# A change to a kernel

A Trainium2 kernel in raw Bass. Each change is traced through the code before it is run; then its result is given, and at the end why.

## The inputs

From the reference program:

~~~python
kernel_name = 'mk_conv_seq_d2_conv_nhwc512_r4_d6e3ec'
~~~

The reference program's inputs, by name, type and shape:

~~~text
x: float32 [8, 32, 32, 128]
L0_conv_ln_scale: float32 [128]
L0_conv_ln_bias: float32 [128]
L0_conv_w_qkv: float32 [128, 384]
L0_conv_b_qkv: float32 [384]
L0_conv_w_out: float32 [128, 128]
L0_conv_b_out: float32 [128]
L1_conv_Win: float32 [128, 128]
L1_conv_b_in: float32 [128]
L1_conv_Wq: float32 [128, 128]
L1_conv_Wk: float32 [128, 128]
L1_conv_Wv: float32 [128, 128]
L1_conv_g1: float32 [128]
L1_conv_be1: float32 [128]
L1_conv_g2: float32 [128]
L1_conv_be2: float32 [128]
L1_conv_Wf1: float32 [128, 256]
L1_conv_bf1: float32 [256]
L1_conv_Wf2: float32 [256, 128]
L1_conv_bf2: float32 [128]
L1_conv_Wout: float32 [128, 128]
L1_conv_bout: float32 [128]
~~~

## The kernel

This version passes the check below. Parts that the changes do not touch are left out, as marked.

~~~python
# ... lines 1 to 5 stand in the diff
T = SIDE * SIDE
TILES = T // P
HALF = 512
HEADS, HD = 8, 16
PAIRS = HEADS // 2
PARTS = 3
ROWS1 = PARTS * 2 * HD
MROW = PARTS * HD
STEPS = PAIRS * TILES
POOL = 4
GRID = SIDE // POOL
POS = GRID * GRID
TOPK = 16
FF = 2 * C
SCALE = HD ** -0.5
SAFE_SQUARES = 60 / SCALE * 2 / 1.02
# ... lines 22 to 61 stand in the diff
    fp32, f32r, bf16, i32 = mybir.dt.float32, mybir.dt.float32r, mybir.dt.bfloat16, mybir.dt.int32
    ALU = mybir.AluOpType
    ACT = mybir.ActivationFunctionType
    AX = mybir.AxisListType
# ... lines 66 to 69 left out
    with ExitStack() as ctx:
        def sb(name, shape, dt=fp32):
            return ctx.enter_context(nc.sbuf_tensor(name, shape, dt))
        def sem(name):
            return ctx.enter_context(nc.semaphore(name))
        wqkv_s, wo_s, win_s = sb("wqkv_s", [P, 3 * C]), sb("wo_s", [P, C]), sb("win_s", [P, C])
        wq1_s, wkv1_s, wf1_s = sb("wq1_s", [P, C]), sb("wkv1_s", [P, 2 * C]), sb("wf1_s", [P, FF])
        wk3 = sb("wk3", [P, PAIRS, PARTS, 2 * HD])
        wf2_s, wout_s = sb("wf2_s", [P, 2, C]), sb("wout_s", [P, C])
        cols = sb("cols", [P, 12])
        LNS, LNB, BQ, BK, G1, BE1, G2, BE2, BO, BF2 = (cols[:, i:i + 1] for i in (0, 1, 2, 3, 4, 5, 6, 7, 10, 11))
# ... lines 81 to 84 left out
        w2o = sb("w2o", [P, 2, C])
# ... lines 86 to 92 left out
        X, xn = sb("X", [P, TILES, C]), sb("xn", [P, TILES, C])
        xhT, xnT = sb("xhT", [P, T]), sb("xnT", [P, T])
        squares, head_mask_b = sb("squares", [P, 2, T], bf16), sb("head_mask_b", [P, 32], bf16)
        peak, prow, flag = sb("peak", [P, 1]), sb("prow", [1, 256]), sb("flag", [1, 1], i32)
        st0, ln0 = sb("st0", [P, TILES, 6]), [sb(f"ln0_{i}", [P, 8, TILES]) for i in range(2)]
        tokx_new, tokx = sb("tokx_new", [P, TILES, C]), sb("tokx", [P, TILES, C])
# ... lines 99 to 107 left out
        tok, tT, q1T = sb("tok", [P, TILES, C]), sb("tT", [P, T]), sb("q1T", [P, T])
        hT, that = sb("hT", [P, 2, T]), sb("that", [P, TILES, C])
        st1, ln1 = sb("st1", [P, TILES, 6]), sb("ln1", [P, 8, TILES])
# ... lines 111 to 123 left out
        E2T = hT[:, 1, :]
        Qt = q1h[:, 0:HALF].rearrange("p (j q) -> p j q", j=PAIRS)
        tok2T, tok2 = Y[:, :, :].rearrange("p t c -> p (t c)"), E2[:, :, :].rearrange("p (t g) k -> p t (g k)", t=TILES)
        k_ones = Y[0:1, :, :].rearrange("o t c -> o (t c)")
        S = ctx.enter_context(nc.psum_tensor("S", [P, 2, T], fp32))
        O = ctx.enter_context(nc.psum_tensor("O", [P, HALF], fp32))
        A = ctx.enter_context(nc.psum_tensor("A", [P, HALF], fp32))
        BC = [ctx.enter_context(nc.psum_tensor(f"BC{i}", [P, HALF], fp32)) for i in range(2)]
# ... lines 132 to 143 left out
        b_filled = [sem("b_filled"), sem("c_filled")]
        b_drained = [sem("b_drained"), sem("c_drained")]
        ln0_ready, xn_ready, that_ready = sem("ln0_ready"), sem("xn_ready"), sem("that_ready")
        before_done = sem("before_done")
        att_done = sem("att_done")
        after_done = sem("after_done")
# ... lines 150 to 153 left out
        stack_in = [sem(f"stack_in{j}") for j in range(PAIRS)]
# ... lines 155 to 173 left out
        def b_after(n, k):
            return b_turn_of[n, k] + 1
# ... lines 176 to 181 left out
        def wait_for_flag(eng, n):
            if n == 0:
                eng.wait_ge(first_dve, FIRST_FLAG)
            else:
                eng.wait_ge(a_drained, a_after(n, "flag", 0))
        block = ctx.enter_context(nc.Block())
        @block.sync
        def _(sp):
            def load_x(n):
                if n > 0:
                    sp.wait_ge(xn_ready, n)
                sp.dma_start(X[:, :, :], x_v[n]).then_inc(x_in, 16)
            def stack(n, j):
                if n > 0:
                    sp.wait_ge(scores_ready, 2 * STEPS * (n - 1) + 2 * TILES * (j + 1))
# ... lines 197 to 223 left out
            def stack1(n):
                for part, q in enumerate((q1h, q1h, q1l)):
                    if part == 0:
                        for h in range(2):
                            sp.wait_ge(b_drained[h], b_after(n, K_Q1 + h))
# ... lines 229 to 234 left out
            def attn_out(n, j):
                if j == 0 and n > 0:
                    for h in range(2):
                        sp.wait_ge(b_drained[h], b_after(n - 1, K_TOK + h))
                sp.wait_ge(on_ready, PAIRS * n + j + 1)
# ... lines 240 to 243 left out
            def store(n):
                for h in range(2):
                    sp.wait_ge(b_drained[h], b_after(n, K_OUT + h))
# ... lines 247 to 249 left out
            for group, loads in (
# ... lines 251 to 255 left out
                for dst, src in loads:
                    sp.dma_start(dst, src).then_inc(group, 16)
# ... lines 258 to 268 left out
            for dst, src in ((wq1_s[:, :], Wq), (wkv1_s[:, 0:C], Wk), (wkv1_s[:, C:2 * C], Wv), (wf1_s[:, :], Wf1),
# ... lines 270 to 272 left out
                sp.dma_start(dst, src).then_inc(weights_in, 16)
# ... lines 274 to 303 left out
            sp.wait_ge(out_done, 2 * 16 * IMAGES)
        @block.gpsimd
        def _(pool):
# ... lines 307 to 309 left out
            def step(n, ins):
                ins.then_inc(consts, 1)
                pool.wait_ge(consts, n)
# ... lines 313 to 327 left out
            def normalise(n):
                wait(ln0_ready, n + 1)
                if n == 1:
                    wait(first_filled, 2)
                else:
                    wait(a_filled, a_after(n - 1, "xn", 1))
                ln = ln0[n % 2]
                for t in range(TILES):
                    ins = pool.tensor_scalar(xn[:, t, :], X[:, t, :], ln[:, 0, t:t + 1], ln[:, 1, t:t + 1],
                                             ALU.subtract, ALU.mult)
                ins.then_inc(xn_ready, 1)
            def place_v(n, j):
                if n == 0:
                    wait(first_dve, 6)
                else:
                    wait(a_drained, a_after(n, "v", 1))
                    wait(pv_done, STEPS * (n - 1) + TILES * (j + 1))
# ... lines 345 to 347 left out
            def means_share(n):
                wait(fold_added, 3)
                wait(ln0_ready, n + 1)
                if n > 0:
                    wait(tokx_moved, n)
                for t in range(TILES):
                    ins = pool.tensor_scalar(tokx_new[:, t, :], win_sum[:, :], ln0[n % 2][:, 0, t:t + 1], None, ALU.mult)
                ins.then_inc(means_ready, 1)
            def square(n):
                wait(a_drained, a_after(n, "k", 1))
                for i, part in enumerate((qh, kh)):
                    ins = pool.tensor_tensor(squares[:, i, :], part[:, :].bitcast(fp32), part[:, :].bitcast(fp32), ALU.mult)
                ins.then_inc(squares_ready, 1)
            def q1_rest(n):
                for h in range(2):
                    wait(b_drained[h], b_after(n, K_Q1 + h))
# ... lines 364 to 369 left out
            def image(n):
                if n > 0:
                    place_v(n, 3)
                    wait(b_drained[1], b_after(n - 1, K_TOK + 1))
                    wait(a_drained, a_after(n, "tokx", 1))
# ... lines 375 to 386 left out
                if n + 2 < IMAGES:
                    normalise(n + 2)
                if n + 1 < IMAGES:
                    for j in range(3):
                        place_v(n + 1, j)
            for n in range(IMAGES):
                image(n)
            q1_rest(IMAGES - 1)
        @block.tensor
        def _(pe):
            def b_turn(n, k):
                if b_turn_of[n, k] > 0:
                    pe.wait_ge(b_drained[k % 2], b_turn_of[n, k])
                return BC[k % 2], b_filled[k % 2]
            def b_ready(n, k):
                pe.wait_ge(b_drained[k % 2], b_after(n, k))
            def a_turn(n, use, i):
                if a_turn_of[n, use, i] > 0:
                    pe.wait_ge(a_drained, a_turn_of[n, use, i])
            def sums_of_squares(bank, filled):
                for i in range(2):
                    for h in range(2):
                        r = 32 * (2 * i + h)
                        mm = pe.matmul(bank[r:r + 32, :], head_mask_b[:, :], squares[:, i, h * HALF:(h + 1) * HALF],
# ... lines 411 to 418 stand in the diff
                        mm = pe.transpose(A[:, t * P:(t + 1) * P], xn[:, 4 * h + t, :], ident[:, :])
                    mm.then_inc(a_filled, 1)
                if s in AT_Q + AT_K:
                    c, h = (0, AT_Q.index(s)) if s in AT_Q else (C, AT_K.index(s))
                    a_turn(n, "k" if c else "q", h)
                    pe.matmul(A[:, :], wqkv_s[:, c:c + C], half(xnT, h), start=True, stop=True).then_inc(a_filled, 1)
                if s in AT_V:
                    a_turn(n, "v", AT_V.index(s))
                    by_token(A, a_filled, [(xnT, wqkv_s[:, 2 * C:3 * C])], AT_V.index(s))
                if s in AT_TOKX:
                    a_turn(n, "tokx", AT_TOKX.index(s))
                    by_token(A, a_filled, [(xhT, win_s[:, :])], AT_TOKX.index(s))
                if s == AT_BOUND:
                    pe.wait_ge(squares_ready, n)
                    a_turn(n, "bound", 0)
                    sums_of_squares(A, a_filled)
                if s == AT_FLAG:
                    a_turn(n, "flag", 0)
                    pe.transpose(A[0:1, 0:P], peak[:, :], ident[:, :]).then_inc(a_filled, 1)
            def row_maxima(n):
                for j in range(PAIRS):
                    pe.wait_ge(stack_in[j], 32 + 16 * STACK_DMAS * (n + 1))
                if n > 0:
                    pe.wait_ge(probs_ready, 2 * STEPS * n)
                pe.sem_inc(pe_passed, 1)
                with pe.Fori(0, TILES) as t:
                    pe.wait_ge(tile_copied, TILES * n + t + 1)
                    for h in range(HEADS):
                        pe.wait_ge(max_drained, MAX_TILES * n + HEADS * t + h + 1)
                        r = 64 * (h % 2)
                        for c in range(2):
                            mm = pe.matmul(S[:, h % 2, c * HALF:(c + 1) * HALF], Qt[r:r + MROW, h // 2, :],
                                           Ks[r:r + MROW, h // 2, c * HALF:(c + 1) * HALF], start=True, stop=True)
                        mm.then_inc(max_filled, 1)
# ... lines 453 to 457 left out
            def scores(n, s, c):
# ... lines 459 to 464 left out
                for a in range(2):
                    head = slice(64 * a, 64 * a + MROW + 1)
                    mm = pe.matmul(S[:, c, a * HALF:(a + 1) * HALF], Ks[head, j, kb * P:(kb + 1) * P],
                                   Qs[head, j, c * HALF:(c + 1) * HALF], start=True, stop=True)
                mm.then_inc(scores_ready, 1)
            def weighted(n, s):
                j, kb = s // TILES, s % TILES
                pe.wait_ge(probs_ready, 2 * STEPS * n + 2 * s + 2)
                if kb == 0:
                    pe.wait_ge(va_ready, PAIRS * n + j + 1)
                    if n > 0 or j > 0:
                        pe.wait_ge(o_turned, PAIRS * n + j)
                for a in range(2):
                    for c in range(2):
                        r = 32 * (2 * a + c)
                        mm = pe.matmul(O[r:r + 32, :], Va[:, kb, 2 * j + a, :], Pr[:, (STEPS * n + s) % 3, c, a * HALF:(a + 1) * HALF],
                                       start=(kb == 0), stop=(kb == TILES - 1))
                mm.then_inc(pv_done, 1)
            def turn4(bank, filled, src, h):
                for t in range(4):
                    mm = pe.transpose(bank[:, t * P:(t + 1) * P], src[:, 4 * h + t, :], ident[:, :])
                mm.then_inc(filled, 1)
            def by_token(bank, filled, pairs, h):
                for t in range(4):
                    c = (4 * h + t) * P
                    for i, (lhs, w) in enumerate(pairs):
                        mm = pe.matmul(bank[:, t * P:(t + 1) * P], lhs[:, c:c + P], w, start=(i == 0),
# ... lines 492 to 512 stand in the diff
                        mm = pe.matmul(bank[0:ROWS1, j * POS:(j + 1) * POS], wk3[:, j, :, :].rearrange("p a b -> p (a b)"),
                                       pooled[:, :], start=True, stop=True)
                    mm.then_inc(filled, 1)
# ... lines 516 to 522 stand in the diff
                        pe.wait_ge(q1_stacked, 16 * STACK1_DMAS * (n + 1))
                    for h in range(2):
# ... lines 525 to 588 stand in the diff
            pe.wait_ge(consts, 2)
            for _ in range(WAKE):
                pe.matmul(FIRST[4][:, 0:P], ident[:, :], ident[:, :], start=True, stop=True)
            for h in range(2):
                pe.wait_ge(xn_ready if h else half_xn, 1)
                turn4(FIRST[6 + h], first_filled, xn, h)
# ... lines 595 to 601 left out
            pe.transpose(BC[0][:, 0:P], wo_s[:, :], ident[:, :])
            pe.transpose(BC[0][:, P:2 * P], wf2_s[:, 0, :], ident[:, :])
            pe.transpose(BC[0][:, 2 * P:3 * P], wf2_s[:, 1, :], ident[:, :]).then_inc(folded, 1)
# ... lines 605 to 607 left out
            pe.matmul(BC[1][:, 0:C], wT[:, 0, :], win_s[:, :], start=True, stop=True)
            pe.matmul(BC[1][:, C:2 * C], wT[:, 1, :], wout_s[:, :], start=True, stop=True)
            pe.matmul(BC[1][:, 2 * C:3 * C], wT[:, 2, :], wout_s[:, :], start=True, stop=True).then_inc(folded, 1)
            pe.matmul(BC[0][:, 0:C], vecB[:, 0, :], win_s[:, :], start=True, stop=True)
            pe.matmul(BC[0][:, C:2 * C], vecB[:, 1, :], wout_s[:, :], start=True, stop=True)
            pe.wait_ge(vsetup, 1)
            pe.matmul(BC[0][:, 2 * C:3 * C], all_ones[:, :], win_s[:, :], start=True, stop=True).then_inc(folded, 1)
# ... lines 615 to 623 left out
            def image(n):
                wait_for_flag(pe, n)
                pe.sem_inc(pe_passed, 1)
                with pe.If(pe.value_load(flag[0:1, 0:1], min_val=0, max_val=HEADS) > 0):
# ... lines 628 to 631 left out
                for s in range(STEPS):
# ... lines 633 to 637 left out
                    if n > 0:
                        before_tasks(n, STEPS + s)
                    if n + 1 < IMAGES:
                        before_tasks(n + 1, s)
                    if n > 1:
                        after_tasks(n - 2, STEPS + s)
                    if n > 0:
                        after_tasks(n - 1, s)
                weighted(n, STEPS - 2)
                weighted(n, STEPS - 1)
            image(0)
            pe.wait_ge(weights_in, 16 * WEIGHT_DMAS)
            pe.wait_ge(first_dve, FIRST_DVE)
            for n in range(1, IMAGES):
                image(n)
            for s in range(AFTER_END):
                for _ in range(WARM.get(s, 0)):
                    for a in range(2):
                        head = slice(64 * a, 64 * a + MROW + 1)
                        pe.matmul(S[:, 0, a * HALF:(a + 1) * HALF], Ks[head, 0, 0:P], Qs[head, 0, 0:HALF], start=True, stop=True)
                after_tasks(IMAGES - 2, STEPS + s)
                after_tasks(IMAGES - 1, s)
        @block.scalar
        def _(act):
            def drain_b(n, k):
                act.wait_ge(b_filled[k % 2], b_after(n, k))
                return BC[k % 2], b_drained[k % 2]
            def exps(n, s, c):
                g = STEPS * n + s
                act.wait_ge(scores_ready, 2 * g + c + 1)
                if c == 0 and g > 2:
# ... lines 669 to 705 stand in the diff
                        act.activation(hT[:, f, :], hT[:, f, :], ACT.Gelu).then_inc(gelu_ready, 1)
            act.wait_ge(fold_in, 16 * FOLD_DMAS)
# ... lines 708 to 720 left out
            act.activation(wT[:, :, :].rearrange("p a c -> p (a c)"), BC[0][:, 0:3 * P], ACT.Copy).then_inc(fold_copied, 1)
            for i, part in enumerate((qh, kh)):
                if i == 1:
                    act.wait_ge(folded, 2)
                    act.activation(wow[:, :], BC[1][:, 0:C], ACT.Copy)
                    act.activation(w2o[:, :, :].rearrange("p a c -> p (a c)"), BC[1][:, C:3 * C], ACT.Copy).then_inc(fold_copied, 1)
# ... lines 727 to 729 left out
            def image(n):
                for s in range(STEPS):
                    exps(n, s, 0)
                    exps(n, s, 1)
                    if n + 1 < IMAGES:
                        before_tasks(n + 1, s)
                    if n > 1:
                        after_tasks(n - 2, STEPS + s)
                    if n > 0:
                        after_tasks(n - 1, s)
            image(0)
            act.wait_ge(weights_in, 16 * WEIGHT_DMAS)
            for n in range(1, IMAGES):
                image(n)
            for s in range(AFTER_END):
                after_tasks(IMAGES - 2, STEPS + s)
                after_tasks(IMAGES - 1, s)
        @block.vector
        def _(dve):
            def step(own, ins):
                ins.then_inc(own[0], 1)
                own[2] += 1
                dve.wait_ge(own[0], own[1] + own[2])
            def drain_a(n, use, i):
                dve.wait_ge(a_filled, a_after(n, use, i))
# ... lines 755 to 764 stand in the diff
                dve.tensor_tensor(v, v_e, v_o, ALU.add)
                step(own, dve.tensor_tensor(d, m_e, m_o, ALU.subtract))
                dve.tensor_scalar(mean, mean, 0.5, None, ALU.mult)
                dve.tensor_scalar(v, v, 1.0 / C, eps, ALU.mult, ALU.add)
                step(own, dve.scalar_tensor_tensor(out=w, in0=d, scalar=0.25, in1=d, op0=ALU.mult, op1=ALU.mult))
                step(own, dve.tensor_tensor(v, v, w, ALU.add))
                dve.tensor_scalar(w, v, -0.5, None, ALU.mult)
                step(own, dve.tensor_scalar(y.bitcast(i32), v.bitcast(i32), -0.5, RSQRT_MAGIC, ALU.mult, ALU.add))
                for k in range(3):
                    step(own, dve.tensor_tensor(g, y, y, ALU.mult))
                    step(own, dve.tensor_tensor(d, g, w, ALU.mult))
                    ins = dve.scalar_tensor_tensor(out=y, in0=d, scalar=1.5, in1=y, op0=ALU.add, op1=ALU.mult)
                    if k < 2:
                        step(own, ins)
                if deviation:
                    step(own, ins)
                    ins = dve.tensor_tensor(ln[:, 6, :], v, y, ALU.mult)
                ins.then_inc(ready, 1)
            def drain_tokx(bank, ln, h):
                for i in range(4):
                    t = 4 * h + i
                    ins = dve.scalar_tensor_tensor(out=tokx_new[:, t, :], in0=bank[:, i * C:(i + 1) * C],
                                                   scalar=ln[:, 6, t:t + 1], in1=tokx_new[:, t, :], op0=ALU.mult, op1=ALU.add)
                return ins
# ... lines 789 to 796 left out
            def bound(own, row):
# ... lines 798 to 803 left out
                return dve.tensor_scalar(flag[:, :], prow[:, 224:225], SAFE_SQUARES, None, ALU.is_gt)
            def before_tasks(n, s):
                if s in AT_Q + AT_K:
                    h = AT_Q.index(s) if s in AT_Q else AT_K.index(s)
                    if s == AT_Q[0]:
                        for j in range(PAIRS):
                            dve.wait_ge(stack_in[j], 32 + 16 * STACK_DMAS * n)
                    drain_a(n, "k" if s in AT_K else "q", h)
                    drain_qk(own_before, A[:, :], s in AT_K, h).then_inc(a_drained, 1)
                if s in AT_V:
                    dve.wait_ge(va_ready, PAIRS * n)
                    drain_a(n, "v", AT_V.index(s))
                    drain_v(A, AT_V.index(s)).then_inc(a_drained, 1)
                if s in AT_TOKX:
                    h = AT_TOKX.index(s)
                    dve.wait_ge(means_ready, n + 1)
                    drain_a(n, "tokx", h)
                    drain_tokx(A, ln0[n % 2], h).then_inc(a_drained, 1)
                if s == AT_BOUND:
                    drain_a(n, "bound", 0)
                    dve.tensor_reduce(peak[:, :], A[:, :], AX.X, ALU.max).then_inc(a_drained, 1)
                if s == AT_FLAG:
                    dve.wait_ge(mrow_in, 16 * HEADS * n)
                    drain_a(n, "flag", 0)
# ... lines 828 to 834 stand in the diff
                dve.sem_inc(dve_passed, 1)
                with dve.Fori(0, TILES) as t:
                    dve.wait_ge(max_filled, MAX_TILES * n + HEADS * t + 1)
                    for a in range(2):
                        head = slice(64 * a, 64 * a + MROW)
                        ins = dve.tensor_copy(Qt[head, :, :], Qs[head, :, bass.ds(t * P, P)].bitcast(fp32))
                    ins.then_inc(tile_copied, 1)
                    for h in range(HEADS):
                        dve.wait_ge(max_filled, MAX_TILES * n + HEADS * t + h + 2)
                        dve.tensor_reduce(mx[:, bass.ds(h * TILES + t, 1)], S[:, h % 2, :], AX.X, ALU.max)\
# ... lines 845 to 847 left out
            def divide_o(n, j):
                own = own_attention
                if n > 0 or j > 0:
                    dve.wait_ge(on_ready, PAIRS * n + j)
                dve.wait_ge(pv_done, STEPS * n + TILES * (j + 1))
                dve.transpose(OT[:, :, :].rearrange("p q e -> p (q e)"), O[:, :]).then_inc(o_turned, 1)
                dve.wait_ge(o_turned, PAIRS * n + j + 1)
                step(own, dve.reciprocal(rden[:, :].unsqueeze(2), OT[:, :, HD:HD + 1]))
                step(own, dve.tensor_tensor(OT[:, :, 0:HD], OT[:, :, 0:HD], rden[:, :].unsqueeze(2).to_broadcast([P, 16, HD]),
                                            ALU.mult))
                if n > 0 or j >= 2:
# ... lines 859 to 866 stand in the diff
                                            ALU.subtract, ALU.mult)
# ... lines 868 to 882 stand in the diff
                        step(own, dve.tensor_reduce(fields.rearrange("p (y x) -> p y x", x=GRID),
# ... lines 884 to 890 stand in the diff
                        for a in range(2):
                            ins = dve.tensor_scalar(K1s[rows1, :, a, :], part[rows1, :, :].bitcast(fp32),
                                                    pair_mask[rows1, a:a + 1], None, ALU.mult)
                        return ins
# ... lines 895 to 897 left out
                    step(own, place(slice(0, ROWS1), k1h))
                    place(low, k1l).then_inc(drained, 1)
# ... lines 900 to 906 stand in the diff
                        bank, drained = drain_b(n, k)
                        ins = dve.tensor_reduce(r8[:, 2 * j + h:2 * j + h + 1], bank[:, :], AX.X, ALU.max)
                        if k < K_RT - 1:
                            ins.then_inc(drained, 1)
# ... lines 911 to 921 stand in the diff
                    step(own, dve.tensor_tensor(rsel[:, :], rB[:, :], ident[0:POS, 0:POS], ALU.mult))
                    step(own, dve.tensor_reduce(rcol[:, :], rsel[:, :], AX.X, ALU.add))
                    dve.tensor_scalar(rgt[:, :], rB[:, :], rcol[:, 0:1], None, ALU.is_gt)
                    step(own, dve.scalar_tensor_tensor(out=rsel[:, :], in0=rB[:, :], scalar=rcol[:, 0:1], in1=below[:, :],
                                                      op0=ALU.is_equal, op1=ALU.mult))
                    step(own, dve.tensor_tensor(rgt[:, :], rgt[:, :], rsel[:, :], ALU.add))
# ... lines 928 to 934 stand in the diff
                                      mask.to_broadcast([P, HEADS, TOPK]), ALU.mult).then_inc(drained, 1)
                    bank, drained = drain_b(n, K_SELV)
# ... lines 937 to 943 stand in the diff
                        step(own, dve.tensor_reduce(m2[:, G * h:G * h + G], sc, AX.X, ALU.max))
# ... lines 945 to 951 stand in the diff
                        step(own, dve.tensor_reduce(den2[:, g], E2[:, g, :], AX.X, ALU.add))
# ... lines 953 to 972 stand in the diff
            dve.memset(all_ones[:, :], 1.0)
            dve.memset(ones_row[:, :], 1.0)
# ... lines 975 to 981 left out
            dve.tensor_copy(iota_f[:, :], iota_i[:, :]).then_inc(vsetup, 1)
# ... lines 983 to 989 stand in the diff
                if t == 3:
                    ins.then_inc(half_xn, 1)
            ins.then_inc(xn_ready, 1)
# ... lines 993 to 1004 left out
            dve.tensor_tensor(tok_bias[:, :], BC[0][:, 0:C], rows[:, 1, :], ALU.add).then_inc(fold_added, 1)
            dve.tensor_tensor(out_bias[:, :], BC[0][:, C:2 * C], rows[:, 2, :], ALU.add).then_inc(fold_added, 1)
            dve.tensor_copy(win_sum[:, :], BC[0][:, 2 * C:3 * C]).then_inc(fold_added, 1)
            dve.wait_ge(first_filled, 9)
            dve.tensor_reduce(peak[:, :], FIRST[4], AX.X, ALU.max).then_inc(first_dve, 1)
            dve.wait_ge(first_filled, 10)
            bound(own, FIRST[5][0:1, 0:P]).then_inc(first_dve, 1)
            assert own[2] == FIRST_STEPS
            dve.wait_ge(means_ready, 1)
            for h in range(2):
                dve.wait_ge(first_filled, 11 + h)
                drain_tokx(BC[h], ln0[0], h).then_inc(first_dve, 1)
            def image(n):
                wait_for_flag(dve, n)
                dve.sem_inc(dve_passed, 1)
                with dve.If(dve.value_load(flag[0:1, 0:1], min_val=0, max_val=HEADS) > 0):
# ... lines 1021 to 1025 left out
                for s in range(STEPS):
                    if s > 0 and s % TILES == 0:
                        divide_o(n, s // TILES - 1)
                    if n > 0:
                        before_tasks(n, STEPS + s)
                    if n + 1 < IMAGES:
                        before_tasks(n + 1, s)
                    if n > 1:
                        after_tasks(n - 2, STEPS + s)
                    if n > 0:
                        after_tasks(n - 1, s)
                    if n == 0 and s == 0:
                        first_norm(1)
                    if s == AT_LN0 and n + 2 < IMAGES:
                        first_norm(n + 2)
                divide_o(n, PAIRS - 1)
            image(0)
            dve.wait_ge(weights_in, 16 * WEIGHT_DMAS)
            for n in range(1, IMAGES):
                image(n)
            for s in range(AFTER_END):
                after_tasks(IMAGES - 2, STEPS + s)
                after_tasks(IMAGES - 1, s)
_INS = ['x', 'L0_conv_ln_scale', 'L0_conv_ln_bias', 'L0_conv_w_qkv', 'L0_conv_b_qkv', 'L0_conv_w_out', 'L0_conv_b_out',
        'L1_conv_Win', 'L1_conv_b_in', 'L1_conv_Wq', 'L1_conv_Wk', 'L1_conv_Wv', 'L1_conv_g1', 'L1_conv_be1',
        'L1_conv_g2', 'L1_conv_be2', 'L1_conv_Wf1', 'L1_conv_bf1', 'L1_conv_Wf2', 'L1_conv_bf2', 'L1_conv_Wout',
        'L1_conv_bout']
_OUTS = [((8, 32, 32, 128), 'float32')]
def kernel(**inputs):
    import numpy as _np
    import concourse.bacc as _bacc
    from concourse import mybir as _mybir
    from concourse.bass_utils import run_bass_kernel_spmd as _run
# ... lines 1059 to 1064 left out
    for i, (shape, dtype) in enumerate(_OUTS):
# ... lines 1066 to 1071 left out
~~~

## The check

Each version is built for the chip and then run in the instruction-level simulator with its race detector on. The run must end, and the outputs must be finite and agree with the reference within bounds. A version can fail by a data race, a semaphore race, a deadlock, NaN or inf, wrong values, a read of memory that it has not written, or a refusal by the build. The simulator fills memory that was never written with NaN and refuses most reads of bytes that still belong to an earlier tile.

## Change 1, to the kernel above

~~~diff
--- before.py
+++ after.py
@@ -1,5 +1,6 @@
 import concourse.bass as bass
 from concourse import mybir
+from collections import namedtuple
 from contextlib import ExitStack
 P = 128
 IMAGES, SIDE, C = 8, 32, 128
@@ -22,40 +23,48 @@
 LN0_EPS, LN1_EPS = 1e-6, 1e-3
 RSQRT_MAGIC = float(0x5F3759DF)
 AT_LN0 = 22
-AT_XN, AT_Q, AT_K, AT_V, AT_TOKX = (10, 12), (15, 17), (19, 21), (23, 31), (32, 33)
+AT_XN, AT_XN_SECOND = (2, 5), (6, 8)
+AT_Q, AT_K, AT_V, AT_TOKX = (15, 17), (19, 21), (23, 25), (29, 33)
 AT_BOUND, AT_FLAG = 26, 28
-AT_TOK, AT_T, AT_Q1, AT_PK, AT_SC, AT_RT, AT_RB = 3, 8, 9, 12, (15, 16, 17, 18), 19, 20
-AT_SEL, AT_S2, AT_E2, AT_PT, AT_TOK2, AT_TT2, AT_T2 = 22, 25, 25, 27, 29, 30, 34
-AT_FF, AT_GELU, AT_OUT = (37, 39), 41, (43, 45)
-AFTER_END = 46
-WARM = {AT_TOK: 4, AT_T: 28, AT_PK: 8, AT_SC[0]: 36, AT_SEL: 8, AT_PT: 16, AT_T2: 22, AT_OUT[0]: 8}
+After = namedtuple("After", "tok norm1 t q1 pk sc rt rb sel s2 exp2 e2 pt tok2 norm2 tt2 t2 ff gelu wout out")
+USUAL = After(tok=3, norm1=8, t=12, q1=13, pk=15, sc=(18, 19, 20, 21), rt=22, rb=23, sel=25, s2=27, exp2=28, e2=28, pt=30,
+              tok2=31, norm2=34, tt2=33, t2=37, ff=(39, 39), gelu=39, wout=40, out=(41, 43))
+ENDING = After(tok=3, norm1=5, t=9, q1=10, pk=12, sc=(15, 16, 17, 18), rt=19, rb=20, sel=21, s2=22, exp2=23, e2=24, pt=25,
+               tok2=26, norm2=27, tt2=27, t2=30, ff=(31, 31), gelu=31, wout=32, out=(33, 34))
+AFTER_END = 44
+def plan(n):
+    return ENDING if n >= IMAGES - 2 else USUAL
+def xn_steps(n):
+    return AT_XN_SECOND if n == 1 else AT_XN
+WARM = {ENDING.tok: 4, ENDING.t: 28, ENDING.pk: 8, ENDING.sc[0]: 36, ENDING.sel: 8, ENDING.pt: 16, ENDING.t2: 22, ENDING.out[0]: 8}
 WAKE = 24
 K_TOK, K_T, K_Q1, K_PK, K_PV, K_SC, K_RT, K_RB, K_SELK, K_SELV = 0, 2, 4, 6, 7, 8, 16, 17, 18, 19
 K_S2, K_PT, K_TOK2, K_TT2, K_T2, K_FF, K_OUT = 20, 22, 24, 26, 28, 30, 34
 FIRST_STEPS = 18
-A_USES = {**{AT_XN[h]: ("xn", h) for h in range(2)}, **{AT_Q[h]: ("q", h) for h in range(2)},
-          **{AT_K[h]: ("k", h) for h in range(2)}, **{AT_V[h]: ("v", h) for h in range(2)},
-          **{AT_TOKX[h]: ("tokx", h) for h in range(2)}, AT_BOUND: ("bound", 0), AT_FLAG: ("flag", 0)}
-B_USES = {AT_TOK: (K_TOK, 2), AT_T: (K_T, 2), AT_Q1: (K_Q1, 2), AT_PK: (K_PK, 2),
-          **{AT_SC[j]: (K_SC + 2 * j, 2) for j in range(PAIRS)}, AT_RT: (K_RT, 1), AT_RB: (K_RB, 1),
-          AT_SEL: (K_SELK, 2), AT_S2: (K_S2, 2), AT_PT: (K_PT, 2), AT_TOK2: (K_TOK2, 2), AT_TT2: (K_TT2, 2),
-          AT_T2: (K_T2, 2), **{AT_FF[f]: (K_FF + 2 * f, 2) for f in range(2)}, **{AT_OUT[h]: (K_OUT + h, 1) for h in range(2)}}
 def a_turns():
     turns = {}
     for g in range(STEPS * (IMAGES + 1)):
         for n in range(1, IMAGES):
-            use = A_USES.get(g - STEPS * (n - 1))
-            if use is not None:
-                turns[n, use[0], use[1]] = len(turns)
+            for use, steps in (("xn", xn_steps(n)), ("q", AT_Q), ("k", AT_K), ("v", AT_V), ("tokx", AT_TOKX),
+                               ("bound", (AT_BOUND,)), ("flag", (AT_FLAG,))):
+                for i, s in enumerate(steps):
+                    if s == g - STEPS * (n - 1):
+                        turns[n, use, i] = len(turns)
     return turns
+def b_uses(at):
+    return ((at.tok, K_TOK, 2), (at.t, K_T, 2), (at.q1, K_Q1, 2), (at.pk, K_PK, 2),
+            *((at.sc[j], K_SC + 2 * j, 2) for j in range(PAIRS)), (at.rt, K_RT, 1), (at.rb, K_RB, 1), (at.sel, K_SELK, 2),
+            (at.s2, K_S2, 2), (at.pt, K_PT, 2), (at.tok2, K_TOK2, 2), (at.tt2, K_TT2, 2), (at.t2, K_T2, 2),
+            *((at.ff[f], K_FF + 2 * f, 2) for f in range(2)), (at.wout, K_OUT, 2))
 def b_turns():
     turns, used = {}, [0, 0]
     for g in range(STEPS * (IMAGES + 3)):
         for n in range(IMAGES):
-            k0, count = B_USES.get(g - STEPS * (n + 1), (0, 0))
-            for k in range(k0, k0 + count):
-                turns[n, k] = used[k % 2]
-                used[k % 2] += 1
+            for s, k0, count in b_uses(plan(n)):
+                if s == g - STEPS * (n + 1):
+                    for k in range(k0, k0 + count):
+                        turns[n, k] = used[k % 2]
+                        used[k % 2] += 1
     return turns
 def two_layers(nc, x, ln_scale, ln_bias, w_qkv, b_qkv, w_out, b_out, Win, b_in, Wq, Wk, Wv, g1, be1, g2, be2,
                Wf1, bf1, Wf2, bf2, Wout, bout, out):
@@ -411,8 +420,8 @@
                                        start=True, stop=True)
                 mm.then_inc(filled, 1)
             def before_tasks(n, s):
-                if s in AT_XN:
-                    h = AT_XN.index(s)
+                if s in xn_steps(n):
+                    h = xn_steps(n).index(s)
                     pe.wait_ge(xn_ready, n + 1)
                     a_turn(n, "xn", h)
                     for t in range(4):
@@ -492,21 +501,22 @@
                                        stop=(i == len(pairs) - 1))
                 mm.then_inc(filled, 1)
             def after_tasks(n, s):
-                if s == AT_TOK:
+                at = plan(n)
+                if s == at.tok:
                     for side in range(2):
                         pe.wait_ge(attn_in[side], 16 * ATTN_DMAS * (PAIRS // 2) * (n + 1))
                     for h in range(2):
                         by_token(*b_turn(n, K_TOK + h), [(attnT, wow[:, :])], h)
-                if s == AT_T:
+                if s == at.t:
                     for h in range(2):
                         pe.wait_ge(that_ready, 4 * n + 1 + h)
                         turn4(*b_turn(n, K_T + h), that, h)
-                if s == AT_Q1:
+                if s == at.q1:
                     for h in range(2):
                         b_ready(n, K_T + h)
                         bank, filled = b_turn(n, K_Q1 + h)
                         pe.matmul(bank[:, :], wq1_s[:, :], half(tT, h), start=True, stop=True).then_inc(filled, 1)
-                if s == AT_PK:
+                if s == at.pk:
                     pe.wait_ge(pooled_ready, 2 * n + 2)
                     bank, filled = b_turn(n, K_PK)
                     for j in range(PAIRS):
@@ -516,7 +526,7 @@
                     bank, filled = b_turn(n, K_PV)
                     pe.matmul(bank[0:POS, 0:2 * C], pooled[:, :], wkv1_s[:, :], start=True, stop=True).then_inc(filled, 1)
                 for j in range(PAIRS):
-                    if s != AT_SC[j]:
+                    if s != at.sc[j]:
                         continue
                     if j == 0:
                         b_ready(n, K_PK)
@@ -525,64 +535,67 @@
                         bank, filled = b_turn(n, K_SC + 2 * j + h)
                         pe.matmul(bank[:, :], K1s[:, j, :, :].rearrange("p a b -> p (a b)"), half(Q1s[0:ROWS1, j, :], h),
                                   start=True, stop=True).then_inc(filled, 1)
-                if s == AT_RT:
+                if s == at.rt:
                     b_ready(n, K_RT - 1)
                     bank, filled = b_turn(n, K_RT)
                     pe.sem_inc(pe_passed, 1)
                     pe.transpose(bank[0:1, 0:P], r1[:, :], ident[:, :]).then_inc(filled, 1)
-                if s == AT_RB:
+                if s == at.rb:
                     b_ready(n, K_RT)
                     bank, filled = b_turn(n, K_RB)
                     pe.matmul(bank[0:POS, 0:POS], ones_row[:, :], red[:, :], start=True, stop=True).then_inc(filled, 1)
-                if s == AT_SEL:
+                if s == at.sel:
                     pe.wait_ge(hot_ready, n + 1)
                     bank, filled = b_turn(n, K_SELK)
                     pe.matmul(bank[:, 0:TOPK], pkv[:, 0:C], hot[:, 0, :], start=True, stop=True).then_inc(filled, 1)
                     bank, filled = b_turn(n, K_SELV)
                     pe.matmul(bank[:, 0:C], hot[:, :, :].rearrange("p a b -> p (a b)"), pkv[:, C:2 * C],
                               start=True, stop=True).then_inc(filled, 1)
-                if s == AT_S2:
+                if s == at.s2:
                     b_ready(n, K_Q1)
                     b_ready(n, K_Q1 + 1)
                     b_ready(n, K_SELK)
                     for h in range(2):
                         by_token(*b_turn(n, K_S2 + h), [(q1T, bd_k[:, :, :].rearrange("p a b -> p (a b)"))], h)
-                if s == AT_PT:
+                if s == at.pt:
                     for h in range(2):
                         pe.wait_ge(e2_ready, 2 * n + 1 + h)
                         turn4(*b_turn(n, K_PT + h), E2[:, :, :].rearrange("p (t h) k -> p t (h k)", t=TILES), h)
-                if s == AT_TOK2:
+                if s == at.tok2:
                     for h in range(2):
                         b_ready(n, K_PT + h)
                         by_token(*b_turn(n, K_TOK2 + h), [(E2T, bd_v[:, :, :].rearrange("p a b -> p (a b)"))], h)
-                if s == AT_TT2:
+                if s == at.tt2:
                     for h in range(2):
                         b_ready(n, K_TOK2 + h)
                         turn4(*b_turn(n, K_TT2 + h), tok2, h)
-                if s == AT_T2:
+                if s == at.t2:
                     for h in range(2):
                         pe.wait_ge(that_ready, 4 * n + 3 + h)
                         turn4(*b_turn(n, K_T2 + h), that, h)
-                if s in AT_FF:
-                    f = AT_FF.index(s)
+                for f in range(2):
+                    if s != at.ff[f]:
+                        continue
                     for h in range(2):
                         b_ready(n, K_T2 + h)
                         bank, filled = b_turn(n, K_FF + 2 * f + h)
                         pe.matmul(bank[:, :], wf1_s[:, f * C:(f + 1) * C], half(tT, h), start=True, stop=True)\
                             .then_inc(filled, 1)
-                if s in AT_OUT:
-                    h = AT_OUT.index(s)
-                    bank, filled = b_turn(n, K_OUT + h)
-                    for t in range(4):
-                        c = (4 * h + t) * P
-                        pe.matmul(bank[:, t * P:(t + 1) * P], tok2T[:, c:c + P], wout_s[:, :], start=(t == 0), stop=False)
+                if s == at.wout:
+                    for h in range(2):
+                        bank, filled = b_turn(n, K_OUT + h)
+                        for t in range(4):
+                            c = (4 * h + t) * P
+                            pe.matmul(bank[:, t * P:(t + 1) * P], tok2T[:, c:c + P], wout_s[:, :], start=(t == 0), stop=False)
+                if s in at.out:
+                    h = at.out.index(s)
                     for f in range(2):
                         pe.wait_ge(gelu_ready, 2 * n + 1 + f)
                         for t in range(4):
                             c = (4 * h + t) * P
-                            mm = pe.matmul(bank[:, t * P:(t + 1) * P], hT[:, f, c:c + P], w2o[:, f, :],
+                            mm = pe.matmul(BC[h][:, t * P:(t + 1) * P], hT[:, f, c:c + P], w2o[:, f, :],
                                            start=False, stop=(t == 3 and f == 1))
-                    mm.then_inc(filled, 1)
+                    mm.then_inc(b_filled[h], 1)
             def by_token_first(bank, lhs, w, h):
                 by_token(bank, first_filled, [(lhs, w)], h)
             pe.sem_inc(max_filled, 1)
@@ -669,37 +682,38 @@
                     act.wait_ge(pv_done, g - 2)
                 act.activation(Pr[:, g % 3, c, :], S[:, c, :], ACT.Exp, scale=SCALE).then_inc(probs_ready, 1)
             def before_tasks(n, s):
-                if s in AT_XN:
-                    h = AT_XN.index(s)
+                if s in xn_steps(n):
+                    h = xn_steps(n).index(s)
                     act.wait_ge(a_filled, a_after(n, "xn", h))
                     act.activation(half(xhT, h), A[:, :], ACT.Copy)
                     act.activation(half(xnT, h), A[:, :], ACT.Identity, bias=LNB, scale=LNS).then_inc(a_drained, 1)
             def after_tasks(n, s):
-                if s in (AT_T, AT_T2):
-                    g, be, k0 = (G1, BE1, K_T) if s == AT_T else (G2, BE2, K_T2)
+                at = plan(n)
+                if s in (at.t, at.t2):
+                    g, be, k0 = (G1, BE1, K_T) if s == at.t else (G2, BE2, K_T2)
                     for h in range(2):
                         bank, drained = drain_b(n, k0 + h)
                         act.activation(half(tT, h), bank[:, :], ACT.Identity, bias=be, scale=g).then_inc(drained, 1)
-                if s == AT_Q1:
+                if s == at.q1:
                     if n > 0:
                         act.wait_ge(q1_stacked, 16 * STACK1_DMAS * n)
                     for h in range(2):
                         bank, drained = drain_b(n, K_Q1 + h)
                         act.activation(half(q1T, h), bank[:, :], ACT.Copy)
                         act.activation(half(q1h, h), bank[:, :], ACT.Copy).then_inc(drained, 1)
-                if s in (AT_PT, AT_TT2):
-                    dst, k0 = {AT_PT: (E2T, K_PT), AT_TT2: (tok2T, K_TT2)}[s]
-                    if s == AT_TT2 and n > 0:
+                if s in (at.pt, at.tt2):
+                    dst, k0 = {at.pt: (E2T, K_PT), at.tt2: (tok2T, K_TT2)}[s]
+                    if s == at.tt2 and n > 0:
                         act.wait_ge(out_done, 2 * 16 * n)
                     for h in range(2):
                         bank, drained = drain_b(n, k0 + h)
                         act.activation(half(dst, h), bank[:, :], ACT.Copy).then_inc(drained, 1)
-                if s == AT_S2:
+                if s == at.exp2:
                     for h in range(2):
                         act.wait_ge(b_drained[h], b_after(n, K_S2 + h))
                         g = slice(TILES * HEADS // 2 * h, TILES * HEADS // 2 * (h + 1))
                         act.activation(E2[:, g, :], E2[:, g, :], ACT.Exp, scale=SCALE).then_inc(e2_exp, 1)
-                if s == AT_GELU:
+                if s == at.gelu:
                     for f in range(2):
                         for h in range(2):
                             act.wait_ge(b_drained[h], b_after(n, K_FF + 2 * f + h))
@@ -755,10 +769,11 @@
             def drain_b(n, k):
                 dve.wait_ge(b_filled[k % 2], b_after(n, k))
                 return BC[k % 2], b_drained[k % 2]
-            def layer_norm(own, src, st, ln, eps, ready, deviation=False):
+            def statistics(src, st):
                 for t in range(TILES):
                     ins = dve.bn_stats(st[:, t, :], src[:, t, :])
-                step(own, ins)
+                return ins
+            def layer_norm(own, st, ln, eps, ready, deviation=False):
                 m_e, v_e, m_o, v_o = (st[:, :, i] for i in (1, 2, 4, 5))
                 mean, y, d, v, w, g = (ln[:, i, :] for i in range(6))
                 dve.tensor_tensor(mean, m_e, m_o, ALU.add)
@@ -828,7 +843,8 @@
                     bound(own_before, A[0:1, 0:P]).then_inc(a_drained, 1)
             def first_norm(n):
                 dve.wait_ge(x_in, 16 * (n + 1))
-                layer_norm(own_before, X, st0, ln0[n % 2], LN0_EPS, ln0_ready, deviation=True)
+                step(own_before, statistics(X, st0))
+                layer_norm(own_before, st0, ln0[n % 2], LN0_EPS, ln0_ready, deviation=True)
             def row_maxima(n):
                 for j in range(PAIRS):
                     dve.wait_ge(stack_in[j], 32 + 16 * STACK_DMAS * (n + 1))
@@ -859,8 +875,6 @@
                     dve.wait_ge(attn_in[j % 2], 16 * ATTN_DMAS * (PAIRS // 2 * n + j // 2))
                 dve.transpose(On[:, j % 2, :], OT[:, :, :].rearrange("p q e -> p (q e)")).then_inc(on_ready, 1)
             def normal_form(own, src):
-                layer_norm(own, src, st1, ln1, LN1_EPS, after_done)
-                own[2] += 1
                 dve.wait_ge(own[0], own[1] + own[2])
                 for t in range(TILES):
                     ins = dve.tensor_scalar(that[:, t, :], src[:, t, :], ln1[:, 0, t:t + 1], ln1[:, 1, t:t + 1],
@@ -868,15 +882,20 @@
                     if t % 4 == 3:
                         ins.then_inc(that_ready, 1)
             def after_tasks(n, s):
+                at = plan(n)
                 own = own_after
-                if s == AT_TOK:
+                if s == at.tok:
                     dve.wait_ge(tokx_moved, n + 1)
                     for h in range(2):
                         bank, drained = drain_b(n, K_TOK + h)
                         dve.tensor_tensor(flat4(tok, h), bank[:, :], flat4(tokx, h), ALU.add).then_inc(drained, 1)
                         dve.wait_ge(drained, b_after(n, K_TOK + h))
+                    step(own, statistics(tok, st1))
+                    layer_norm(own, st1, ln1, LN1_EPS, after_done)
+                    own[2] += 1
+                if s == at.norm1:
                     normal_form(own, tok)
-                if s == AT_T:
+                if s == at.t:
                     for h in range(2):
                         dve.wait_ge(b_drained[h], b_after(n, K_T + h))
                         fields = pooled[:, POS // 2 * h:POS // 2 * (h + 1)]
@@ -884,7 +903,7 @@
                                                     half(tT, h).rearrange("p (y a x b) -> p y x a b", y=GRID // 2, a=POOL, x=GRID),
                                                     AX.XY, ALU.add))
                         dve.tensor_scalar(fields, fields, 1.0 / POOL ** 2, None, ALU.mult).then_inc(pooled_ready, 1)
-                if s == AT_PK:
+                if s == at.pk:
                     bank, drained = drain_b(n, K_PK)
                     keys = bank[0:ROWS1, 0:PAIRS * POS].rearrange("p (j k) -> p j k", j=PAIRS)
                     def place(rows1, part):
@@ -900,7 +919,7 @@
                     bank, drained = drain_b(n, K_PV)
                     dve.tensor_copy(pkv[:, :], bank[0:POS, 0:2 * C]).then_inc(drained, 1)
                 for j in range(PAIRS):
-                    if s != AT_SC[j]:
+                    if s != at.sc[j]:
                         continue
                     for h in range(2):
                         k = K_SC + 2 * j + h
@@ -911,11 +930,11 @@
                     if j == PAIRS - 1:
                         step(own, ins)
                         dve.tensor_reduce(r1[:, :], r8[:, :], AX.X, ALU.max).then_inc(b_drained[1], 1)
-                if s == AT_RT:
+                if s == at.rt:
                     bank, drained = drain_b(n, K_RT)
                     step(own, dve.tensor_copy(rrow[:, :], bank[0:1, 0:P]))
                     dve.tensor_tensor(red[:, :], rrow[:, 0:POS], rrow[:, POS:2 * POS], ALU.max).then_inc(drained, 1)
-                if s == AT_RB:
+                if s == at.rb:
                     bank, drained = drain_b(n, K_RB)
                     dve.tensor_copy(rB[:, :], bank[0:POS, 0:POS]).then_inc(drained, 1)
                     dve.wait_ge(drained, b_after(n, K_RB))
@@ -928,7 +947,7 @@
                     step(own, dve.tensor_reduce(rank[:, :], rgt[:, :], AX.X, ALU.add))
                     dve.tensor_scalar(hot[:, :, :], iota_f[:, :].unsqueeze(1).to_broadcast([POS, HEADS, TOPK]),
                                       rank[:, 0:1], None, ALU.is_equal).then_inc(hot_ready, 1)
-                if s == AT_SEL:
+                if s == at.sel:
                     mask = head_mask[:, :].unsqueeze(2)
                     bank, drained = drain_b(n, K_SELK)
                     dve.tensor_tensor(bd_k[:, :, :], bank[:, 0:TOPK].unsqueeze(1).to_broadcast([P, HEADS, TOPK]),
@@ -937,7 +956,7 @@
                     dve.tensor_tensor(bd_v[:, :, :], bank[:, 0:C].rearrange("p (h d) -> p h d", h=HEADS),
                                       mask.to_broadcast([P, HEADS, HD]), ALU.mult).then_inc(drained, 1)
                 G = TILES * HEADS // 2
-                if s == AT_S2:
+                if s == at.s2:
                     for h in range(2):
                         bank, drained = drain_b(n, K_S2 + h)
                         sc = bank[:, :].rearrange("p (g k) -> p g k", k=TOPK)
@@ -945,7 +964,7 @@
                         dve.tensor_tensor(E2[:, G * h:G * h + G, :], sc,
                                           m2[:, G * h:G * h + G].unsqueeze(2).to_broadcast([P, G, TOPK]),
                                           ALU.subtract).then_inc(drained, 1)
-                if s == AT_E2:
+                if s == at.e2:
                     for h in range(2):
                         g = slice(G * h, G * h + G)
                         dve.wait_ge(e2_exp, 2 * n + 1 + h)
@@ -953,20 +972,26 @@
                         step(own, dve.reciprocal(m2[:, g], den2[:, g]))
                         dve.tensor_tensor(E2[:, g, :], E2[:, g, :], m2[:, g].unsqueeze(2).to_broadcast([P, G, TOPK]),
                                           ALU.mult).then_inc(e2_ready, 1)
-                if s == AT_TOK2:
+                if s == at.tok2:
                     for h in range(2):
                         bank, drained = drain_b(n, K_TOK2 + h)
                         dve.tensor_tensor(flat4(tok2, h), bank[:, :], flat4(tok, h), ALU.add).then_inc(drained, 1)
                         dve.wait_ge(drained, b_after(n, K_TOK2 + h))
+                    step(own, statistics(tok2, st1))
+                if s == at.norm2 - 2:
+                    layer_norm(own, st1, ln1, LN1_EPS, after_done)
+                    own[2] += 1
+                if s == at.norm2:
                     normal_form(own, tok2)
-                if s in AT_FF:
-                    f = AT_FF.index(s)
+                for f in range(2):
+                    if s != at.ff[f]:
+                        continue
                     for h in range(2):
                         bank, drained = drain_b(n, K_FF + 2 * f + h)
                         dve.tensor_scalar(hT[:, f, h * HALF:(h + 1) * HALF], bank[:, :], cols[:, 8 + f:9 + f], None, ALU.add)\
                             .then_inc(drained, 1)
-                if s in AT_OUT:
-                    h = AT_OUT.index(s)
+                if s in at.out:
+                    h = at.out.index(s)
                     bank, drained = drain_b(n, K_OUT + h)
                     dve.tensor_tensor(tiles4(Y, h), bank[:, :].rearrange("p (t c) -> p t c", t=4),
                                       out_bias[:, :].unsqueeze(1).to_broadcast([P, 4, C]), ALU.add).then_inc(drained, 1)
@@ -983,7 +1008,8 @@
             own_before, own_after, own_attention = [before_done, 0, 0], [after_done, 0, 0], [att_done, 0, 0]
             own = [first_steps, 0, 0]
             dve.wait_ge(x_in, 16)
-            layer_norm(own, X, st0, ln0[0], LN0_EPS, ln0_ready, deviation=True)
+            step(own, statistics(X, st0))
+            layer_norm(own, st0, ln0[0], LN0_EPS, ln0_ready, deviation=True)
             dve.wait_ge(ln0_ready, 1)
             for t in range(TILES):
                 ins = dve.tensor_scalar(xn[:, t, :], X[:, t, :], ln0[0][:, 0, t:t + 1], ln0[0][:, 1, t:t + 1], ALU.subtract, ALU.mult)
~~~

### Trace

1. The diff, in order.
- Header: `AT_XN` becomes (2, 5), or (6, 8) for image 1. `AT_V` and `AT_TOKX` move. The B-side steps become two plans: `USUAL`, and `ENDING` for n >= 6. `a_turns` and `b_turns` follow them.
- PE: `before_tasks` uses `xn_steps(n)`. In `after_tasks`, the output product splits into `wout` (tok2T into both BC banks) and `out` (hT into `BC[h]`, with `b_filled[h]`).
- ScalarE: the exp moves to `exp2`, and the rest of `after_tasks` uses `at`.
- VectorE: `statistics` is split from `layer_norm`, and `normal_form` moves to `norm1`/`norm2`. This touches `st1`, `ln1`, `that` and `after_done`.
- First norm: statistics and then the norm, in the same place as before.

2. Constants: TILES = 1024/128 = 8, STEPS = 4*8 = 32, IMAGES = 8. During image m the engines run `before_tasks(m, 32+s)`, `before_tasks(m+1, s)`, `after_tasks(m-2, 32+s)` and `after_tasks(m-1, s)`, in that order. `plan(5)` is USUAL; `plan(6)` and `plan(7)` are ENDING.

3. Bank A. Is xhT overwritten before its last reader? `tokx` half 1 runs at 33, which is step 1 of the next image, and the following `xn` begins at 2. ScalarE waits on `a_filled` for that xn transpose, which PE issues later. The Trainium skill's TensorE page says that matmuls start and complete in program order, so the tokx reads are finished. For image 1, xn at 6 and 8 precedes q at 15. The order of turns by g matches the code (33 of n at g before 2 of n+1). Bank A closes there.

4. Pool against the moved V and tokx steps. V is drained at 23 and 25 after `va_ready >= PAIRS*n`, and `place_v(n,3)` of the previous image is placed at that image's start. `place_v(n+1, j)` waits for the drain at 25 and for `pv_done`. tokx half 0 at 29 waits for `means_ready`, which follows `tokx_moved`. `ln0[n % 2]` is last read at step 1 of image n and rewritten at step 22. The lines inside pool's `image` are partly left out; nothing printed conflicts.

5. LayerNorm state in the USUAL plan. Statistics of tok2 come at 31, `layer_norm` at 32, `normal_form` at 34 (step 2 of the next image), and tok of the next image at 3. `st1` and `ln1` therefore do not overlap. `own[2]` rises by one after the final `then_inc(ready, 1)`, and the wait in `normal_form` reads that total. No other `step(own_after, ...)` lies between 32 and 34, or between 3 and 8 when combined with the older image. The count holds.

6. Is `that` free when `norm1` rewrites it in the usual plan? T2 of n-2 reads it at 37, which is step 5. The FF drain at 39 (step 7) makes VectorE wait on `b_filled` for a matmul that PE issues after those transposes, and norm1 is at 8. That FF wait orders the overwrite.

7. The same question in image 7, where n = 5 is USUAL and n = 6 is ENDING. PE at step 5 runs `after_tasks(5, 37)`: it waits for `that_ready` 23 and 24 (given at VectorE's step 2) and for the bank turns, then does `turn4(..., that, h)`. VectorE at step 5 has no task for n = 5 at 37; `after_tasks(6, 5)` is `at.norm1`, so `normal_form(own, tok)` writes `that[:, t, :]`.

8. What would hold VectorE back? Its last PE-related wait is `drain_b(6, K_TOK + 1)` at step 3. PE issues that product at step 3, before T2 of image 5. Then come `wait_ge(drained, ...)`, the `step` waits on `after_done`, and the wait that opens `normal_form`; all of these are raised by VectorE itself. `before_tasks(8, ...)` does not exist, and `before_tasks(7, 32+s)` ends at s = 1. The FF drain of n = 5 is at step 7, too late. `divide_o` comes at 8. Nothing orders VectorE's write of `that` with PE's T2 reads. In the old code norm1 sat directly behind the TOK fill, which PE issued after T2 at 34, so the fill wait ordered the pair; ENDING puts norm1 at 5 while T2 of the preceding image has moved to 37. The two also run close in time: VectorE needs only statistics and some small operations, while PE advances two exp-paced steps.

9. Bank turns in image 7. `wout` of n = 5 is at 40 (step 8) and takes the turns of `K_OUT` and `K_OUT+1`. `out` half 0 is at step 9, half 1 at step 11. ENDING `t` for n = 6 is at step 9, so turn (6, K_T+1) is one after (5, K_OUT+1). PE at step 9 waits for `b_drained[1]` to include the drain of K_OUT+1, whose `b_filled[1]` PE itself increments only at step 11. This is a certain hang, four steps after the race. In earlier images t is at 12, after 11, so there the turns close.

10. ENDING's norm2: `at.norm2 - 2` = 25, yet the statistics of tok2 are taken at 26. `layer_norm` would use tok's old statistics and give wrong values for images 6 and 7. This is reached only beyond the hang.

11. Other new pieces. The split output group: `start=(t == 0)` at `wout` clears the bank's bits, the rest overwrite at disjoint columns, and `out` adds with `start=False`; no other write enters the banks between 40 and 43 in the usual plan. For `exp2` = `e2` = 28, VectorE waits on `e2_exp` and ScalarE on `b_drained`, without a cycle. Both FF products at 39 use four turns that VectorE drains in the same order.

12. Weighing. Three faults exist, all in the passage into ENDING. The unordered overwrite of `that` at step 5 of image 7 is met before the stuck turn at step 9, and the stale statistics come last. The race does not depend on the schedule as an ordering fault, since no wait joins the two accesses. The forecast is a data race on `that`, with the hang as the nearest rival.

Verdict before the run: it fails with a data race (chance of passing: 2 in 100).

### Result

The version failed with a data race.

~~~text
RaceCondition: Single-core race (core 0)
WRITE(that) without proper synchronization with prior op READ(that) which is PE instruction #2720, but this WRITE is only synchronized with PE instructions through #2703.
Prior Instruction I-6423 :  PE Matmult wait:S[b_drained]>=105 out=[dt.float32@BC0_set:[[512, 128], [1, 128]]] in=[dt.float32@ident_set:[[128, 128], [1, 128]], dt.float32@that_set:[[1024, 128], [1, 128]]] start_tensor_calc=True stop_tensor_calc=True is_transpose=True tile_size=(128, 128) tile_position=(0, 0) 
Current Instruction I-12446 : DVE TensorScalarPtr wait:S[after_done]>=284 out=[dt.float32@that_set:[[1024, 128], [1, 128]]] in=[dt.float32@tok_set:[[1024, 128], [1, 128]], dt.float32@ln1_set:[[64, 128], [1, 1]], dt.float32@ln1_set+8:[[64, 128], [1, 1]]] op0=AluOpType.subtract reverse0=False op1=AluOpType.mult reverse1=False apply_transpose=False is_tensor_scalar_addr=False is_scalar_tensor_tensor=False is_tensor_tensor_scan=False negate_second_output=False 
~~~

## Trying a fix

Steps 7 and 8 found it: the WRITE(that) is image 6's norm1=5, the READ(that) image 5's t2=37; VectorE is ordered only through PE #2703, not #2720. The repair must also cure the turns of step 9 and the norm2 of step 10, all in the ENDING plan.

~~~diff
--- before.py
+++ after.py
@@ -30,9 +30,9 @@
 USUAL = After(tok=3, norm1=8, t=12, q1=13, pk=15, sc=(18, 19, 20, 21), rt=22, rb=23, sel=25, s2=27, exp2=28, e2=28, pt=30,
               tok2=31, norm2=34, tt2=33, t2=37, ff=(39, 39), gelu=39, wout=40, out=(41, 43))
-ENDING = After(tok=3, norm1=5, t=9, q1=10, pk=12, sc=(15, 16, 17, 18), rt=19, rb=20, sel=21, s2=22, exp2=23, e2=24, pt=25,
-               tok2=26, norm2=27, tt2=27, t2=30, ff=(31, 31), gelu=31, wout=32, out=(33, 34))
+ENDING = After(tok=3, norm1=8, t=12, q1=13, pk=15, sc=(18, 19, 20, 21), rt=22, rb=23, sel=24, s2=25, exp2=26, e2=27, pt=28,
+               tok2=29, norm2=31, tt2=30, t2=33, ff=(34, 34), gelu=34, wout=35, out=(36, 37))
 AFTER_END = 44
 def plan(n):
-    return ENDING if n >= IMAGES - 2 else USUAL
+    return ENDING if n == IMAGES - 1 else USUAL
 def xn_steps(n):
     return AT_XN_SECOND if n == 1 else AT_XN
~~~

Every passage now meets a USUAL tail: FF at step 7 orders norm1 at 8 behind T2 at 5, and t at 12 follows the last output at 11. Image 7 alone takes ENDING, so its out at 37 meets no next tok. norm2 - 2 = 29 runs after the statistics in that step. Both tails fit AFTER_END = 44. The remaining risk is the left-out order of the sync and Pool queues, and a fault hidden in the last steps. Chance of passing: 86 in 100.

The patched version passed the check.

The pass confirms that the edits to `ENDING` and to `plan(n)` together clear the race, the stuck turn of step 9 and the early norm of step 10; no run tested one alone, and the patched version was not run on a chip. Existing waits now order the accesses, so the patch cures the fault. It gives up the short plan for image 6 and the earlier steps of image 7's, whose last output moves from 34 to 37.

## Why change 1 failed

The rule, from the message, is that a write must be ordered after the prior read, on another engine too. Before the change, T2 (34) of the older image came ahead of the TOK fill on PE, and VectorE waited for that fill in front of its norm.

A chip would be exposed too: the Trainium skill's architecture overview calls unsynchronised access between engines a real hazard. Not run.

The trace in hindsight. The trace's forecast was right. Steps 7 and 8 decided it.

Two side statements are false. Step 2, "the engines run `before_tasks(m, 32+s)`": ScalarE's `image` prints only `before_tasks(n + 1, s)`. Step 12, "all in the passage into ENDING": the statistics fault (25 before 26) lies inside `ENDING` and hits images 6 and 7.

The hang of step 9 recounts correctly from the code but was not run. The patched version lacks it (`t=12`, after `out` at 11 of the image before). It also lacks step 10's fault: `tok2=29`, `norm2=31` put the norm at 29, behind the statistics in program order. Step 4 rested partly on left-out pool lines.

To carry over. When software-pipeline stages get a second timetable, lay the last old-plan item beside the first new-plan item and, for each shared buffer, find the wait, or the chain of waits, that orders the new write after the old item's last read on the other engine.
